# A change to a kernel

A Trainium2 kernel in raw Bass. Each change is traced through the code before it is run; then its result is given, and at the end why.

## The inputs

From the reference program:

~~~python
kernel_name = 'mk_adj_preln_d1_adj_r2_df2ebb'
_drawn_inputs = setup_inputs
def setup_inputs(seed: int=0):
    np.random.seed(seed)
    _w = jnp.asarray
    def _rec_inputs():
        import jax
        import jax.numpy as jnp
        _gk = jax.random.key(seed)
        x = -0.0001538 + 1 * jax.random.normal(jax.random.fold_in(_gk, 1), (32, 256, 384), jnp.float32)
        _a = jax.random.bernoulli(jax.random.fold_in(_gk, 2), 0.0625, (32, 256, 256))
        _a = jnp.logical_or(_a, jnp.eye(256, dtype=bool))
        adj = _a
        return (x, adj)
    x, adj = _rec_inputs()
    def _L0_gnn_setup():
        import jax, jax.numpy as jnp
        import numpy as np
        B, S, H = (4, 1024, 384)
        NUM_HEADS = 6
        HEAD_SIZE = H // NUM_HEADS
        NEG = -9000000000000000.0
        def _heads(x):
            b, s, _ = x.shape
            return x.reshape(b, s, NUM_HEADS, HEAD_SIZE).transpose(0, 2, 1, 3)
        key = jax.random.key(seed)
        ks = jax.random.split(key, 10)
        seq_inputs = jax.random.normal(ks[0], (B, S, H), dtype=jnp.float32)
        gm = jax.random.randint(ks[1], (B, S, S), 0, 2) > 0
        graph_mask = gm | jnp.eye(S, dtype=bool)[None]
        sc = 1.0 / np.sqrt(H)
        Wq = jax.random.normal(ks[2], (H, H), dtype=jnp.float32) * sc
        bq = jnp.zeros((H,), dtype=jnp.float32)
        Wk = jax.random.normal(ks[3], (H, H), dtype=jnp.float32) * sc
        bk = jnp.zeros((H,), dtype=jnp.float32)
        Wv = jax.random.normal(ks[4], (H, H), dtype=jnp.float32) * sc
        bv = jnp.zeros((H,), dtype=jnp.float32)
        Wf = jax.random.normal(ks[5], (H, H), dtype=jnp.float32) * sc
        bf = jnp.zeros((H,), dtype=jnp.float32)
        return {'seq_inputs': seq_inputs, 'Wq': Wq, 'bq': bq, 'Wk': Wk, 'bk': bk, 'Wv': Wv, 'bv': bv, 'Wf': Wf, 'bf': bf, 'graph_mask': graph_mask}
    _L0_gnn_all = _L0_gnn_setup()
    _L0_gnn_in = {k: v for k, v in _L0_gnn_all.items() if k in ('Wq', 'bq', 'Wk', 'bk', 'Wv', 'bv', 'Wf', 'bf')}
    del _L0_gnn_all
    return {'x': x, 'adj': adj, 'L0_gnn_Wq': _L0_gnn_in['Wq'], 'L0_gnn_bq': _L0_gnn_in['bq'], 'L0_gnn_Wk': _L0_gnn_in['Wk'], 'L0_gnn_bk': _L0_gnn_in['bk'], 'L0_gnn_Wv': _L0_gnn_in['Wv'], 'L0_gnn_bv': _L0_gnn_in['bv'], 'L0_gnn_Wf': _L0_gnn_in['Wf'], 'L0_gnn_bf': _L0_gnn_in['bf']}
def setup_inputs(seed=0):
    import zlib
    import numpy as np
    out = dict(_drawn_inputs(seed))
    spreads = {'L0_gnn_bq': (0.0, 0.8),
     'L0_gnn_bk': (0.0, 0.8),
     'L0_gnn_bv': (0.0, 0.1),
     'L0_gnn_bf': (0.0, 0.1)}
    factors = {}
    for name, (base, spread) in spreads.items():
        noise = np.random.default_rng([zlib.crc32(name.encode()), seed]).standard_normal(out[name].shape)
        drawn = base * np.exp(spread * noise) if base else spread * noise
        out[name] = jnp.asarray(drawn.astype(out[name].dtype))
    for name, factor in factors.items():
        out[name] = (out[name] * factor).astype(out[name].dtype)
    return out
~~~

## The kernel

This version passes the check below.

~~~python
import math
from contextlib import ExitStack
import concourse.bass as bass
from concourse import mybir
F32 = mybir.dt.float32
F16 = mybir.dt.float16
I32 = mybir.dt.int32
ALU = mybir.AluOpType
ACT = mybir.ActivationFunctionType
AX_X = mybir.AxisListType.X
P = 128
HEADS = 6
EPS = 1e-5
NEG = -9000000000000000.0
H_SCALE = 2.0 ** 10
P_SCALE = 2.0 ** 14
P_RAISE = math.log(P_SCALE)
TOP = 2.0 ** 14
LEAST = 2.0 ** -60
LEAST_QK = 2.0 ** -10
W_COL = (0, 1, 4)
EXPONENT = 0x7F800000
WARM_UPS = 22
WARM_UPS_MORE = 14
FAR = 3.0e38
RING = 4
def gnn_attention(nc, x, adj, Wq, bq, Wk, bk, Wv, bv, Wf, bf, out):
    B, S, H = x.shape
    D = H // HEADS
    C = H // P
    QT = S // P
    V1 = D + 1
    UNITS = QT * C
    GROUPS = UNITS // 2
    LAG = 4
    assert D * 2 == P and QT == 2 and C == 3 and B % 2 == 0
    ctx = ExitStack()
    with ctx:
        def sb(name, shape, dt):
            return ctx.enter_context(nc.sbuf_tensor(name, shape, dt))
        def bank(name):
            return ctx.enter_context(nc.psum_tensor(name, [P, 512], F32))
        def sem(name):
            return ctx.enter_context(nc.semaphore(name))
        w_raw = sb("w_raw", [P, 4, C, H], F32)
        w_hi = sb("w_hi", [P, 4, C, H], F16)
        w_lo = sb("w_lo", [P, 4, C, H], F16)
        qk_bias = sb("qk_bias", [P, 2, C], F32)
        qk_bias_s = sb("qk_bias_s", [P, 2, C], F32)
        bv_col = sb("bv_col", [P, C], F32)
        bv_wide = sb("bv_wide", [P, C, P], F32)
        bf_row = sb("bf_row", [1, H], F32)
        ones_row = sb("ones_row", [1, P], F32)
        bf_full = sb("bf_full", [P, H], F32)
        zeros = sb("zeros", [P, P], F32)
        ident = sb("ident", [P, P], F32)
        half = sb("half", [P, QT], F32)
        p_raise = sb("p_raise", [P, 1], F32)
        peak = sb("peak", [P, 6], F32)
        peak_all = sb("peak_all", [P, 6], F32)
        qkv_bound = sb("qkv_bound", [P, 6], F32)
        qkv_scale = sb("qkv_scale", [P, 6], F32)
        qkv_unscale = sb("qkv_unscale", [P, 6], F32)
        f_bound = sb("f_bound", [P, 1], F32)
        f_scale = sb("f_scale", [P, 1], F32)
        f_unscale = sb("f_unscale", [P, 1], F32)
        qkv_ratio = sb("qkv_ratio", [P, 3], F32)
        logit_product = sb("logit_product", [P, 2], F32)
        logit_unscale = sb("logit_unscale", [P, 1], F32)
        mask_scale = sb("mask_scale", [P, 1], F32)
        out_unscale = sb("out_unscale", [P, 1], F32)
        x_in = [sb(f"x_in{p}", [P, QT, H], F32) for p in range(RING)]
        adj_in = [sb(f"adj_in{p}", [P, QT, S], adj.dtype) for p in range(2)]
        residual = [sb(f"residual{p}", [P, QT, H], F32) for p in range(RING)]
        mask = [sb(f"mask{p}", [P, QT, S], F32) for p in range(2)]
        stats = sb("stats", [P, QT, 6], F32)
        mean_var = sb("mean_var", [P, QT, 2], F32)
        var_s = sb("var_s", [P, QT], F32)
        neg_mean = sb("neg_mean", [P, QT], F32)
        rstd = sb("rstd", [P, QT], F32)
        normed = sb("normed", [P, QT, H], F32)
        h_hi = [sb(f"h_hi{p}", [P, C, S], F16) for p in range(2)]
        h_lo = [sb(f"h_lo{p}", [P, C, S], F16) for p in range(2)]
        qk32 = [sb(f"qk32_{j}", [P, 2, S], F32) for j in range(C)]
        split = [[sb(f"split{p}_{j}", [P, 4, S], F16) for j in range(C)] for p in range(2)]
        v_hi = [sb(f"v_hi{p}", [P, QT, HEADS, V1], F16) for p in range(2)]
        v_lo = [sb(f"v_lo{p}", [P, QT, HEADS, D], F16) for p in range(2)]
        logits = [sb(f"logits{u}", [P, 2, S], F32) for u in range(3)]
        least = [sb(f"least{u}", [P, 2], F32) for u in range(3)]
        raised = [sb(f"raised{u}", [P, 2], F32) for u in range(3)]
        probs = [sb(f"probs{u}", [P, 2, S], F32) for u in range(3)]
        p_rows = [sb(f"p_rows{u}", [P, 2, 2, S], F16) for u in range(UNITS)]
        p_cols = [sb(f"p_cols{u}", [P, 2, 2, QT, P], F16) for u in range(UNITS)]
        inv_sum = [sb(f"inv_sum{t}", [P, HEADS], F32) for t in range(QT)]
        context = [sb(f"context{t}", [P, HEADS, D], F32) for t in range(QT)]
        ct_hi = [sb(f"ct_hi{t}", [P, C, P], F16) for t in range(QT)]
        ct_lo = [sb(f"ct_lo{t}", [P, C, P], F16) for t in range(QT)]
        result = [sb(f"result{t}", [P, H], F32) for t in range(QT)]
        score_bank = [bank("scores0"), bank("scores1")]
        peak_bank = bank("peaks")
        ctx_bank = bank("ctx")
        ring = [bank(f"ring{n}") for n in range(4)]
        R_HT = ring[0:2]
        R_QK = [ring[0], ring[3], ring[2]]
        R_V = [ring[3], ring[2]]
        R_CT = [ring[1], ring[0]]
        R_OUT = [ring[1], ring[3]]
        ctx_ps = ctx_bank[:, 0:HEADS * V1].rearrange("p (h d) -> p h d", h=HEADS)
        w_in = [sem(f"w_in{n}") for n in range(4)]
        small_in = sem("small_in")
        x_loaded = [sem(f"x_loaded{p}") for p in range(RING)]
        adj_loaded = [sem(f"adj_loaded{p}") for p in range(2)]
        p_placed = [sem(f"p_placed{u}") for u in range(UNITS)]
        out_stored = [sem(f"out_stored{t}") for t in range(QT)]
        dve_chain = sem("dve_chain")
        pool_const = sem("pool_const")
        peak_ready = sem("peak_ready")
        peaks_spread = sem("peaks_spread")
        peaks_joined = sem("peaks_joined")
        pool_chain = sem("pool_chain")
        scales_ready = sem("scales_ready")
        factors_ready = sem("factors_ready")
        wide_ready = sem("wide_ready")
        table_loaded = sem("table_loaded")
        w_hi_ready = sem("w_hi_ready")
        w_lo_ready = sem("w_lo_ready")
        bias_ps_ready = sem("bias_ps_ready")
        bf_ready = sem("bf_ready")
        ones_ready = sem("ones_ready")
        moments = sem("moments")
        var_ready = sem("var_ready")
        rstd_ready = sem("rstd_ready")
        norm_ready = sem("norm_ready")
        mask_ready = sem("mask_ready")
        residual_ready = sem("residual_ready")
        ht_ready = sem("ht_ready")
        h_hi_ready = sem("h_hi_ready")
        h_lo_ready = sem("h_lo_ready")
        qk_ready = sem("qk_ready")
        qk32_ready = sem("qk32_ready")
        qk_hi_ready = sem("qk_hi_ready")
        qk_lo_ready = sem("qk_lo_ready")
        v_ready = sem("v_ready")
        v_hi_ready = sem("v_hi_ready")
        v_lo_ready = sem("v_lo_ready")
        scores_ready = sem("scores_ready")
        logits_ready = sem("logits_ready")
        probs_ready = sem("probs_ready")
        raised_ready = sem("raised_ready")
        p_hi_ready = sem("p_hi_ready")
        p_lo_ready = sem("p_lo_ready")
        ctx_ready = sem("ctx_ready")
        inv_ready = sem("inv_ready")
        context_ready = sem("context_ready")
        ct_ready = sem("ct_ready")
        ct_hi_ready = sem("ct_hi_ready")
        ct_lo_ready = sem("ct_lo_ready")
        out_ready = sem("out_ready")
        result_ready = sem("result_ready")
        class Batch:
            def __init__(self, k):
                self.k, self.parity, self.slot = k, k % 2, k % RING
            def __add__(self, n):
                return Batch(self.k + n)
            def exists(self):
                return 0 <= self.k < B
            def count(self, per, extra=0):
                return self.k * per + extra
            def dma_count(self, buffers):
                return (self.k // buffers + 1) * 16
        def wait(eng, s, value):
            if value > 0:
                eng.wait_ge(s, value)
        def pair(j):
            return slice(j * P, (j + 1) * P)
        def w_scale(n):
            return f_scale[:, 0:1] if n == 3 else qkv_scale[:, W_COL[n]:W_COL[n] + 1]
        def cycles(cycle):
            for k in range(0, B + 2):
                cycle(Batch(k))
        x_v = x.rearrange("b (t p) h -> b p t h", p=P)
        adj_v = adj.rearrange("b (t p) k -> b p t k", p=P)
        out_v = out.rearrange("b (t p) h -> b t p h", p=P)
        block = ctx.enter_context(nc.Block())
        @block.sync
        def _(sp):
            def load_x(b):
                sp.dma_start(x_in[b.slot][:], x_v[b.k]).then_inc(x_loaded[b.slot], 16)
            def load_adj(b):
                sp.dma_start(adj_in[b.parity][:], adj_v[b.k]).then_inc(adj_loaded[b.parity], 16)
            def store(b, t):
                wait(sp, result_ready, b.count(2, t + 1))
                sp.dma_start(out_v[b.k, t], result[t][:]).then_inc(out_stored[t], 16)
            def transpose_probs(b, u):
                wait(sp, p_lo_ready, b.count(UNITS, u + 1))
                sp.dma_start_transpose(p_cols[u][:].rearrange("p w a s q -> p (w a s) q"),
                                       p_rows[u][:].rearrange("p w a k -> p (w a k)")).then_inc(p_placed[u], 16)
            def load_w(n, W):
                sp.dma_start(w_raw[:, n], W.rearrange("(c p) n -> p c n", p=P)).then_inc(w_in[n], 16)
            load_x(Batch(0))
            load_w(0, Wq)
            load_w(1, Wk)
            load_w(2, Wv)
            load_w(3, Wf)
            load_adj(Batch(0))
            for k in range(1, RING):
                load_x(Batch(k))
            load_adj(Batch(1))
            sp.wait_ge(mask_ready, 2)
            load_adj(Batch(2))
            def cycle(b):
                here, before, front = b.exists(), (b + -1).exists(), (b + 1).exists()
                if before:
                    transpose_probs(b + -1, 4)
                if (b + -2).exists():
                    store(b + -2, 0)
                if before:
                    transpose_probs(b + -1, 5)
                if here:
                    transpose_probs(b, 0)
                if (b + -2).exists():
                    store(b + -2, 1)
                if here and (b + 4).exists():
                    wait(sp, residual_ready, b.count(2, 2))
                    load_x(b + 4)
                if here:
                    transpose_probs(b, 1)
                if here:
                    transpose_probs(b, 2)
                if (b + 3).exists() and front:
                    wait(sp, mask_ready, (b + 1).count(2, 2))
                    load_adj(b + 3)
                if here:
                    transpose_probs(b, 3)
            cycles(cycle)
            for t in range(QT):
                sp.wait_ge(out_stored[t], 16 * (B + 1))
        @block.gpsimd
        def _(pool):
            def normalise(b):
                wait(pool, var_ready, b.count(2, 2))
                pool.tensor_tensor(rstd[:], var_s[:], half[:], ALU.pow).then_inc(rstd_ready, 1)
                pool.wait_ge(rstd_ready, b.count(1, 1))
                wait(pool, ht_ready, b.count(2, 0))
                for t in range(QT):
                    pool.tensor_scalar(normed[:, t], x_in[b.slot][:, t], neg_mean[:, t:t + 1],
                                       rstd[:, t:t + 1], ALU.add, ALU.mult).then_inc(norm_ready, 1)
            def make_mask(b):
                wait(pool, adj_loaded[b.parity], b.dma_count(2))
                wait(pool, logits_ready, (b + -1).count(2 * UNITS, 0))
                for t in range(QT):
                    pool.tensor_scalar(mask[b.parity][:, t], adj_in[b.parity][:, t], -1.0,
                                       mask_scale[:, 0:1], ALU.add, ALU.mult).then_inc(mask_ready, 1)
            def split_lo(b, j):
                wait(pool, qk_hi_ready, b.count(C, j + 1))
                pool.tensor_tensor(split[b.parity][j][:, 0:4:3, :], qk32[j][:], split[b.parity][j][:, 1:3, :],
                                   ALU.subtract).then_inc(qk_lo_ready, 1)
            def add_bias(b):
                wait(pool, x_loaded[b.slot], b.dma_count(RING))
                if (b + -RING).exists():
                    wait(pool, result_ready, (b + -RING).count(2, 2))
                for t in range(QT):
                    pool.tensor_tensor(residual[b.slot][:, t], x_in[b.slot][:, t], bf_full[:],
                                       ALU.add).then_inc(residual_ready, 1)
            def probs_lo(b, u):
                wait(pool, p_hi_ready, b.count(UNITS, u + 1))
                pool.tensor_tensor(p_rows[u][:, 1], probs[u % 3][:], p_rows[u][:, 0],
                                   ALU.subtract).then_inc(p_lo_ready, 1)
            pool.memset(ident[:], 0.0).then_inc(pool_const, 1)
            pool.memset(half[:], -0.5).then_inc(pool_const, 1)
            pool.memset(ones_row[:], 1.0).then_inc(pool_const, 1)
            pool.memset(p_raise[:], P_RAISE).then_inc(pool_const, 1)
            pool.wait_ge(pool_const, 4)
            pool.affine_select(out=ident[:], in_=ident[:], compare_op=ALU.not_equal, fill=1.0, base=0,
                               pattern=[[-1, P]], channel_multiplier=1).then_inc(pool_const, 1)
            normalise(Batch(0))
            def chained(count):
                pool.wait_ge(pool_chain, count)
            pool.wait_ge(small_in, 64)
            pool.wait_ge(scales_ready, 1)
            pool.tensor_tensor(qkv_ratio[:, 0:2], qkv_scale[:, 2:4], qkv_unscale[:, 0:2],
                               ALU.mult).then_inc(pool_chain, 1)
            pool.tensor_tensor(logit_product[:, 0:1], qkv_unscale[:, 2:3], qkv_unscale[:, 3:4],
                               ALU.mult).then_inc(pool_chain, 1)
            pool.tensor_tensor(logit_product[:, 1:2], qkv_scale[:, 2:3], qkv_scale[:, 3:4],
                               ALU.mult).then_inc(pool_chain, 1)
            for n in range(2):
                pool.tensor_scalar(qk_bias_s[:, n], qk_bias[:, n], qkv_scale[:, 2 + n:3 + n], None,
                                   ALU.mult).then_inc(factors_ready, 1)
            chained(3)
            pool.tensor_scalar(qkv_ratio[:, 0:2], qkv_ratio[:, 0:2], 1.0 / H_SCALE, None,
                               ALU.mult).then_inc(factors_ready, 1)
            pool.tensor_scalar(logit_unscale[:], logit_product[:, 0:1], -1.0 / D ** 0.5, None,
                               ALU.mult).then_inc(factors_ready, 1)
            pool.tensor_scalar(mask_scale[:], logit_product[:, 1:2], -NEG * D ** 0.5, None,
                               ALU.mult).then_inc(factors_ready, 1)
            pool.wait_ge(factors_ready, 5)
            make_mask(Batch(0))
            split_lo(Batch(0), 0)
            normalise(Batch(1))
            split_lo(Batch(0), 1)
            split_lo(Batch(0), 2)
            pool.wait_ge(bf_ready, 1)
            add_bias(Batch(0))
            def cycle(b):
                here, before, front = b.exists(), (b + -1).exists(), (b + 1).exists()
                if before:
                    probs_lo(b + -1, 5)
                if (b + 2).exists():
                    normalise(b + 2)
                if here:
                    probs_lo(b, 0)
                if front:
                    make_mask(b + 1)
                if here:
                    probs_lo(b, 1)
                if front:
                    split_lo(b + 1, 0)
                if here:
                    probs_lo(b, 2)
                if front:
                    split_lo(b + 1, 1)
                if here:
                    probs_lo(b, 3)
                if front:
                    add_bias(b + 1)
                if here:
                    probs_lo(b, 4)
                if front:
                    split_lo(b + 1, 2)
            cycles(cycle)
        @block.scalar
        def _(act):
            def exps(b, u):
                wait(act, p_lo_ready, b.count(UNITS, u - 2))
                wait(act, logits_ready, b.count(2 * UNITS, 2 * u + 2))
                act.activation(raised[u % 3][:], least[u % 3][:], ACT.Identity,
                               bias=p_raise[:, 0:1]).then_inc(raised_ready, 1)
                wait(act, raised_ready, b.count(UNITS, u + 1))
                for a in range(2):
                    act.activation(probs[u % 3][:, a], logits[u % 3][:, a], ACT.Exp,
                                   bias=raised[u % 3][:, a:a + 1], scale=-1.0).then_inc(probs_ready, 1)
            def probs_hi(b, u):
                wait(act, probs_ready, b.count(2 * UNITS, 2 * u + 2))
                act.activation(p_rows[u][:, 0], probs[u % 3][:], ACT.Copy).then_inc(p_hi_ready, 1)
            def h_hi_part(b):
                for n, (c0, c1, src) in enumerate(((0, 2, R_HT[0]), (2, 3, R_HT[1]))):
                    wait(act, ht_ready, b.count(2, n + 1))
                    act.activation(h_hi[b.parity][:, c0:c1].rearrange("p c s -> p (c s)"),
                                   src[:, 0:(c1 - c0) * S], ACT.Relu).then_inc(h_hi_ready, 1)
            def qk_full(b, j):
                wait(act, qk_ready, b.count(C, j + 1))
                for n in range(2):
                    act.activation(qk32[j][:, n], R_QK[j][:, n * S:(n + 1) * S], ACT.Identity,
                                   bias=qk_bias_s[:, n, j:j + 1], scale=qkv_ratio[:, n:n + 1])\
                       .then_inc(qk32_ready, 1)
            def v_hi_part(b, t):
                wait(act, v_ready, b.count(2, t + 1))
                act.activation(v_hi[b.parity][:, t, :, 0:D], R_V[t][:, 0:H].rearrange("p (h d) -> p h d", d=D),
                               ACT.Copy, scale=qkv_ratio[:, 2:3]).then_inc(v_hi_ready, 1)
            def context_hi(b, t):
                wait(act, ct_ready, b.count(2, t + 1))
                act.activation(ct_hi[t][:].rearrange("p c q -> p (c q)"), R_CT[t][:, 0:H],
                               ACT.Copy).then_inc(ct_hi_ready, 1)
            def weights_hi(n, cols=slice(0, H)):
                act.activation(w_hi[:, n, :, cols], w_raw[:, n, :, cols], ACT.Copy,
                               scale=w_scale(n)).then_inc(w_hi_ready, 1)
            def load_column(dst, src):
                act.dma_start(dst, src.rearrange("(c p) -> p c", p=P),
                              allow_slow_non_contiguous=True).then_inc(small_in, 16)
            load_column(qk_bias[:, 0], bq)
            load_column(qk_bias[:, 1], bk)
            load_column(bv_col[:], bv)
            act.dma_start(bf_row[:], bf.rearrange("(a n) -> a n", a=1)).then_inc(small_in, 16)
            act.wait_ge(dve_chain, 1)
            act.wait_ge(pool_const, 5)
            act.activation(bv_wide[:, 0], zeros[:], ACT.Exp).then_inc(table_loaded, 1)
            act.wait_ge(table_loaded, 1)
            h_hi_part(Batch(0))
            act.wait_ge(scales_ready, 1)
            for j in range(C):
                for n in range(2):
                    weights_hi(n, pair(j))
            act.wait_ge(factors_ready, 5)
            qk_full(Batch(0), 0)
            act.wait_ge(small_in, 64)
            for c in range(C):
                act.activation(bv_wide[:, c], zeros[:], ACT.Identity,
                               bias=bv_col[:, c:c + 1]).then_inc(wide_ready, 1)
            qk_full(Batch(0), 1)
            qk_full(Batch(0), 2)
            act.wait_ge(bias_ps_ready, 1)
            act.activation(bf_full[:], ctx_bank[:, 0:H], ACT.Copy).then_inc(bf_ready, 1)
            act.wait_ge(scales_ready, 2)
            weights_hi(2)
            def cycle(b):
                here, before, front = b.exists(), (b + -1).exists(), (b + 1).exists()
                if front:
                    h_hi_part(b + 1)
                if here:
                    exps(b, 0)
                    probs_hi(b, 0)
                if here:
                    if b.k != 0:
                        v_hi_part(b, 1)
                    exps(b, 1)
                    probs_hi(b, 1)
                if b.k == 0:
                    v_hi_part(b, 0)
                    v_hi_part(b, 1)
                if front:
                    qk_full(b + 1, 0)
                if before:
                    context_hi(b + -1, 0)
                if here:
                    exps(b, 2)
                    probs_hi(b, 2)
                if front:
                    qk_full(b + 1, 1)
                if here:
                    exps(b, 3)
                    probs_hi(b, 3)
                if front:
                    qk_full(b + 1, 2)
                if here:
                    exps(b, 4)
                    probs_hi(b, 4)
                if b.k == 0:
                    act.wait_ge(scales_ready, 3)
                    weights_hi(3)
                if before:
                    context_hi(b + -1, 1)
                if here:
                    exps(b, 5)
                    probs_hi(b, 5)
                if front:
                    v_hi_part(b + 1, 0)
            cycles(cycle)
        @block.vector
        def _(dve):
            chain = [0]
            def step(*instructions):
                for i in instructions:
                    i.then_inc(dve_chain, 1)
                chain[0] += len(instructions)
                dve.wait_ge(dve_chain, chain[0])
            def mask_and_max(b, u):
                t, j = u // C, u % C
                wait(dve, scores_ready, b.count(GROUPS, u // 2 + 1))
                if u == 0:
                    wait(dve, mask_ready, b.count(2, 2))
                wait(dve, probs_ready, b.count(2 * UNITS, 2 * u - 4))
                for a in range(2):
                    dve.tensor_tensor_reduce(
                        out=logits[u % 3][:, a], in0=score_bank[a][:, u % 2 * S:(u % 2 + 1) * S],
                        in1=mask[b.parity][:, t], scale=logit_unscale[:, 0:1], scalar=FAR,
                        op0=ALU.add, op1=ALU.min, accum_out=least[u % 3][:, a:a + 1]).then_inc(logits_ready, 1)
            def h_lo_part(b):
                for n, (c0, c1, src) in enumerate(((0, 2, R_HT[0]), (2, 3, R_HT[1]))):
                    wait(dve, h_hi_ready, b.count(2, n + 1))
                    dve.scalar_tensor_tensor(
                        out=h_lo[b.parity][:, c0:c1].rearrange("p c s -> p (c s)"), in0=src[:, 0:(c1 - c0) * S],
                        scalar=0.0, in1=h_hi[b.parity][:, c0:c1].rearrange("p c s -> p (c s)"),
                        op0=ALU.max, op1=ALU.subtract).then_inc(h_lo_ready, 1)
            def qk_hi_part(b, j):
                wait(dve, qk32_ready, b.count(2 * C, 2 * j + 2))
                dve.tensor_copy(split[b.parity][j][:, 1:3], qk32[j][:]).then_inc(qk_hi_ready, 1)
            def v_lo_part(b, t):
                wait(dve, v_hi_ready, b.count(2, t + 1))
                dve.scalar_tensor_tensor(
                    out=v_lo[b.parity][:, t], in0=R_V[t][:, 0:H].rearrange("p (h d) -> p h d", d=D),
                    scalar=qkv_ratio[:, 2:3], in1=v_hi[b.parity][:, t, :, 0:D],
                    op0=ALU.mult, op1=ALU.subtract).then_inc(v_lo_ready, 1)
            def divide(b, t):
                wait(dve, ctx_ready, b.count(UNITS, C * (t + 1)))
                dve.reciprocal(inv_sum[t][:], ctx_ps[:, :, D]).then_inc(inv_ready, 1)
                dve.wait_ge(inv_ready, b.count(2, t + 1))
                dve.tensor_tensor(context[t][:], ctx_ps[:, :, 0:D],
                                  inv_sum[t][:].unsqueeze(2).to_broadcast([P, HEADS, D]),
                                  ALU.mult).then_inc(context_ready, 1)
            def context_lo(b, t):
                wait(dve, ct_hi_ready, b.count(2, t + 1))
                dve.tensor_tensor(ct_lo[t][:].rearrange("p c q -> p (c q)"), R_CT[t][:, 0:H],
                                  ct_hi[t][:].rearrange("p c q -> p (c q)"),
                                  ALU.subtract).then_inc(ct_lo_ready, 1)
            def finish(b, t):
                wait(dve, out_ready, b.count(2, t + 1))
                wait(dve, residual_ready, b.count(2, t + 1))
                wait(dve, out_stored[t], b.count(16, 16))
                dve.scalar_tensor_tensor(out=result[t][:], in0=R_OUT[t][:, 0:H], scalar=out_unscale[:, 0:1],
                                         in1=residual[b.slot][:, t], op0=ALU.mult,
                                         op1=ALU.add).then_inc(result_ready, 1)
            def layer_stats(b, parts):
                if 0 in parts:
                    wait(dve, x_loaded[b.slot], b.dma_count(RING))
                for t in parts:
                    dve.bn_stats(out=stats[:, t], in_=x_in[b.slot][:, t]).then_inc(moments, 1)
                if 1 not in parts:
                    return
                for t in range(QT):
                    dve.wait_ge(moments, b.count(4, t + 1))
                    dve.bn_aggr(out=mean_var[:, t], in_=stats[:, t]).then_inc(moments, 1)
                dve.wait_ge(moments, b.count(4, 4))
                wait(dve, norm_ready, b.count(2, 0))
                dve.tensor_scalar(var_s[:], mean_var[:, :, 1], EPS, H_SCALE ** -2, ALU.add,
                                  ALU.mult).then_inc(var_ready, 1)
                dve.tensor_scalar(neg_mean[:], mean_var[:, :, 0], -1.0, None,
                                  ALU.mult).then_inc(var_ready, 1)
            def weight_peak(n, out):
                dve.wait_ge(w_in[n], 16)
                dve.tensor_reduce(out, w_raw[:, n].rearrange("p c n -> p (c n)"), AX_X, ALU.max,
                                  apply_absolute_value=True).then_inc(peak_ready, 1)
            def powers(cols, bounds, scales, unscales, nth):
                step(dve.tensor_scalar(bounds[:, cols].bitcast(I32), bounds[:, cols].bitcast(I32), EXPONENT, None,
                                       ALU.bitwise_and))
                step(dve.tensor_scalar(unscales[:, cols], bounds[:, cols], 1.0 / TOP, None, ALU.mult))
                dve.reciprocal(scales[:, cols], unscales[:, cols]).then_inc(scales_ready, 1)
                dve.wait_ge(scales_ready, nth)
            def join_peaks(spread, cols, nth):
                dve.wait_ge(peaks_spread, nth)
                n = cols.stop - cols.start
                dve.tensor_reduce(peak_all[:, cols], spread[:, 0:n * P].rearrange("p (n q) -> p n q", n=n), AX_X,
                                  ALU.max).then_inc(peaks_joined, 1)
                dve.wait_ge(peaks_joined, nth)
            def weights_lo(n, nth, cols=slice(0, H)):
                dve.wait_ge(w_hi_ready, nth)
                dve.scalar_tensor_tensor(
                    out=w_lo[:, n, :, cols], in0=w_raw[:, n, :, cols], scalar=w_scale(n),
                    in1=w_hi[:, n, :, cols], op0=ALU.mult, op1=ALU.subtract).then_inc(w_lo_ready, 1)
            for t in range(QT):
                dve.sem_inc(out_stored[t], 16)
            step(dve.memset(zeros[:], 0.0))
            for p in range(2):
                dve.memset(v_hi[p][:, :, :, D:V1], 1.0).then_inc(ones_ready, 1)
            layer_stats(Batch(0), (0, 1))
            weight_peak(0, peak[:, 0:1])
            weight_peak(1, peak[:, 1:2])
            dve.wait_ge(small_in, 64)
            for n in range(2):
                dve.tensor_reduce(peak[:, 2 + n:3 + n], qk_bias[:, n], AX_X, ALU.max,
                                  apply_absolute_value=True).then_inc(peak_ready, 1)
            join_peaks(peak_bank, slice(0, 4), 1)
            step(dve.tensor_scalar(qkv_bound[:, 0:2], peak_all[:, 0:2], LEAST, None, ALU.max),
                 dve.scalar_tensor_tensor(out=qkv_bound[:, 2:4], in0=peak_all[:, 0:2], scalar=float(H),
                                          in1=peak_all[:, 2:4], op0=ALU.mult, op1=ALU.add))
            step(dve.tensor_scalar(qkv_bound[:, 2:4], qkv_bound[:, 2:4], LEAST_QK, None, ALU.max))
            powers(slice(0, 4), qkv_bound, qkv_scale, qkv_unscale, 1)
            h_lo_part(Batch(0))
            for j in range(C):
                for n in range(2):
                    weights_lo(n, 2 * j + n + 1, pair(j))
            qk_hi_part(Batch(0), 0)
            layer_stats(Batch(1), (0, 1))
            qk_hi_part(Batch(0), 1)
            weight_peak(2, peak[:, 4:5])
            qk_hi_part(Batch(0), 2)
            join_peaks(peak_bank, slice(4, 5), 2)
            step(dve.tensor_scalar(qkv_bound[:, 4:5], peak_all[:, 4:5], LEAST, None, ALU.max),
                 dve.tensor_scalar(qkv_bound[:, 5:6], peak_all[:, 4:5], float(H), LEAST, ALU.mult, ALU.max))
            powers(slice(4, 6), qkv_bound, qkv_scale, qkv_unscale, 2)
            step(dve.scalar_tensor_tensor(out=qkv_ratio[:, 2:3], in0=qkv_scale[:, 5:6], scalar=1.0 / H_SCALE,
                                          in1=qkv_unscale[:, 4:5], op0=ALU.mult, op1=ALU.mult))
            weights_lo(2, 7)
            def scale_output():
                join_peaks(ring[1], slice(5, 6), 3)
                step(dve.tensor_scalar(f_bound[:], peak_all[:, 5:6], LEAST, None, ALU.max))
                powers(slice(0, 1), f_bound, f_scale, f_unscale, 3)
                step(dve.tensor_tensor(out_unscale[:], qkv_unscale[:, 5:6], f_unscale[:], ALU.mult))
            def cycle(b):
                here, before, front = b.exists(), (b + -1).exists(), (b + 1).exists()
                if here:
                    mask_and_max(b, 0)
                if before:
                    divide(b + -1, 0)
                if front:
                    h_lo_part(b + 1)
                if here:
                    mask_and_max(b, 1)
                if b.k == 0:
                    v_lo_part(b, 0)
                if here:
                    v_lo_part(b, 1)
                if (b + -2).exists():
                    finish(b + -2, 1)
                if b.k == 0:
                    weight_peak(3, peak[:, 5:6])
                    layer_stats(b + 2, (0, 1))
                if here:
                    mask_and_max(b, 2)
                if front:
                    qk_hi_part(b + 1, 0)
                if before:
                    context_lo(b + -1, 0)
                if here:
                    mask_and_max(b, 3)
                if before:
                    divide(b + -1, 1)
                if front:
                    qk_hi_part(b + 1, 1)
                if (b + 3).exists():
                    layer_stats(b + 3, (0,))
                if b.k == 0:
                    scale_output()
                if here:
                    mask_and_max(b, 4)
                if front:
                    qk_hi_part(b + 1, 2)
                if (b + 3).exists():
                    layer_stats(b + 3, (1,))
                if here:
                    mask_and_max(b, 5)
                if b.k == 0:
                    weights_lo(3, 8)
                if before:
                    finish(b + -1, 0)
                    context_lo(b + -1, 1)
                if front:
                    v_lo_part(b + 1, 0)
            cycles(cycle)
        @block.tensor
        def _(pe):
            def three(out_ap, a_hi, a_lo, m_hi, m_lo, first, last):
                pe.matmul(out_ap, a_hi, m_hi, start=first, stop=False)
                pe.matmul(out_ap, a_hi, m_lo, start=False, stop=False)
                return pe.matmul(out_ap, a_lo, m_hi, start=False, stop=last)
            def transpose_h(b):
                for t in range(QT):
                    wait(pe, norm_ready, b.count(2, t + 1))
                for n, (c0, c1, dst) in enumerate(((0, 2, R_HT[0]), (2, 3, R_HT[1]))):
                    if (b + -3).exists():
                        if n == 0:
                            wait(pe, ct_lo_ready, (b + -3).count(2, 2))
                        else:
                            wait(pe, result_ready, (b + -3).count(2, 1))
                    for c in range(c0, c1):
                        for t in range(QT):
                            o = (c - c0) * S + t * P
                            mm = pe.transpose(dst[:, o:o + P], normed[:, t, c * P:(c + 1) * P], ident[:])
                    mm.then_inc(ht_ready, 1)
            def project_qk(b, j, parts=(0, 1)):
                if j == 0:
                    wait(pe, h_lo_ready, b.count(2, 2))
                if j == 1 and (b + -3).exists():
                    wait(pe, result_ready, (b + -3).count(2, 2))
                elif j == 1 and (b + -1).exists():
                    wait(pe, v_lo_ready, (b + -1).count(2, 1))
                if j == 2 and (b + -1).exists():
                    wait(pe, v_lo_ready, (b + -1).count(2, 2))
                for n in parts:
                    if not (b + -1).exists():
                        pe.wait_ge(w_lo_ready, 2 * j + n + 1)
                    for c in range(C):
                        col = pair(j)
                        mm = three(R_QK[j][:, n * S:(n + 1) * S], w_hi[:, n, c, col], w_lo[:, n, c, col],
                                   h_hi[b.parity][:, c], h_lo[b.parity][:, c], c == 0, c == C - 1)
                if 1 in parts:
                    mm.then_inc(qk_ready, 1)
            def project_v(b, t, chunks=range(C)):
                if not (b + -1).exists():
                    pe.wait_ge(w_lo_ready, 7)
                    pe.wait_ge(ones_ready, 2)
                if 0 in chunks:
                    wait(pe, qk32_ready, b.count(2 * C, 4 + 2 * t))
                for c in chunks:
                    tok = slice(t * P, (t + 1) * P)
                    mm = three(R_V[t][:, 0:H], h_hi[b.parity][:, c, tok], h_lo[b.parity][:, c, tok],
                               w_hi[:, 2, c], w_lo[:, 2, c], c == 0, c == C - 1)
                if C - 1 in chunks:
                    mm.then_inc(v_ready, 1)
            def scores(b, g):
                for u in (2 * g, 2 * g + 1):
                    if u < C:
                        wait(pe, qk_hi_ready, b.count(C, u + 1))
                        wait(pe, qk_lo_ready, b.count(C, u + 1))
                wait(pe, logits_ready, b.count(2 * UNITS, 4 * g))
                for u in (2 * g, 2 * g + 1):
                    t, tile = u // C, split[b.parity][u % C]
                    for n, (q, k) in enumerate(((1, 2), (1, 3), (0, 2))):
                        for a in range(2):
                            own = slice(D * a, D * a + D)
                            mm = pe.matmul(score_bank[a][:, u % 2 * S:(u % 2 + 1) * S],
                                           tile[own, q, t * P:(t + 1) * P], tile[own, k],
                                           start=(n == 0), stop=(n == 2))
                mm.then_inc(scores_ready, 1)
            def apply_probs(b, u):
                t, j = u // C, u % C
                wait(pe, p_placed[u], b.count(16, 16))
                if u == 0:
                    wait(pe, v_lo_ready, b.count(2, 2))
                if j == 0:
                    wait(pe, context_ready, b.count(2, t))
                for a in range(2):
                    h = 2 * j + a
                    for s in range(QT):
                        hi, lo = p_cols[u][:, 0, a, s], p_cols[u][:, 1, a, s]
                        vh, vl = v_hi[b.parity][:, s, h], v_lo[b.parity][:, s, h]
                        pe.matmul(ctx_ps[:, h], hi, vh, start=(s == 0), stop=False)
                        pe.matmul(ctx_ps[:, h, 0:D], hi, vl, start=False, stop=False)
                        mm = pe.matmul(ctx_ps[:, h], lo, vh, start=False, stop=(s == QT - 1))
                mm.then_inc(ctx_ready, 1)
            def transpose_context(b, t):
                wait(pe, context_ready, b.count(2, t + 1))
                if t == 0 and (b + -1).exists():
                    wait(pe, result_ready, (b + -1).count(2, 1))
                if t == 1 and (b + 2).exists():
                    wait(pe, qk32_ready, (b + 2).count(2 * C, 2))
                for c in range(C):
                    mm = pe.transpose(R_CT[t][:, c * P:(c + 1) * P],
                                      context[t][:, 2 * c:2 * c + 2].rearrange("p h d -> p (h d)"), ident[:])
                mm.then_inc(ct_ready, 1)
            def project_out(b, t):
                wait(pe, ct_lo_ready, b.count(2, t + 1))
                if t == 1 and (b + 2).exists():
                    wait(pe, v_lo_ready, (b + 2).count(2, 1))
                for c in range(C):
                    mm = three(R_OUT[t][:, 0:H], ct_hi[t][:, c], ct_lo[t][:, c],
                               w_hi[:, 3, c], w_lo[:, 3, c], c == 0, c == C - 1)
                mm.then_inc(out_ready, 1)
            pe.wait_ge(dve_chain, 1)
            for _ in range(WARM_UPS):
                pe.matmul(ring[2][:, 0:P], zeros[:], zeros[:], start=True, stop=True)
            def spread_peaks(bank, cols):
                for n in range(cols.start, cols.stop):
                    o = (n - cols.start) * P
                    mm = pe.transpose(bank[:, o:o + P], peak[:, n:n + 1].to_broadcast([P, P]), ident[:])
                mm.then_inc(peaks_spread, 1)
            pe.wait_ge(pool_const, 5)
            transpose_h(Batch(0))
            pe.wait_ge(peak_ready, 4)
            spread_peaks(peak_bank, slice(0, 4))
            for _ in range(WARM_UPS_MORE):
                pe.matmul(ring[2][:, 0:P], zeros[:], zeros[:], start=True, stop=True)
            for j in range(C):
                project_qk(Batch(0), j)
            pe.wait_ge(small_in, 64)
            pe.matmul(ctx_bank[:, 0:H], ones_row[:], bf_row[:], start=True, stop=False)
            pe.wait_ge(wide_ready, C)
            pe.wait_ge(w_in[3], 16)
            for c in range(C):
                mm = pe.matmul(ctx_bank[:, 0:H], bv_wide[:, c], w_raw[:, 3, c], start=False, stop=(c == C - 1))
            mm.then_inc(bias_ps_ready, 1)
            pe.wait_ge(peak_ready, 5)
            pe.wait_ge(peaks_joined, 1)
            spread_peaks(peak_bank, slice(4, 5))
            def cycle(b):
                here, before, front = b.exists(), (b + -1).exists(), (b + 1).exists()
                def attend(u):
                    if here and u % 2 == 0:
                        scores(b, u // 2)
                    if u < LAG:
                        if before:
                            apply_probs(b + -1, UNITS - LAG + u)
                    elif here:
                        apply_probs(b, u - LAG)
                attend(0)
                if front:
                    transpose_h(b + 1)
                if (b + -2).exists():
                    project_out(b + -2, 1)
                attend(1)
                if b.k == 0:
                    project_v(b, 0)
                    project_v(b, 1)
                if front:
                    project_qk(b + 1, 0)
                attend(2)
                if before:
                    transpose_context(b + -1, 0)
                if front:
                    project_qk(b + 1, 1)
                if b.k == 0:
                    pe.wait_ge(peak_ready, 6)
                    spread_peaks(ring[1], slice(5, 6))
                attend(3)
                if front:
                    project_qk(b + 1, 2)
                if b.k == 0:
                    pe.wait_ge(bf_ready, 1)
                attend(4)
                if b.k == 1:
                    pe.wait_ge(w_lo_ready, 8)
                if before:
                    project_out(b + -1, 0)
                if front:
                    project_v(b + 1, 0, (0,))
                attend(5)
                if before:
                    transpose_context(b + -1, 1)
                if front:
                    project_v(b + 1, 0, (1, 2))
                    project_v(b + 1, 1)
            cycles(cycle)
_INS = ['x', 'adj', 'L0_gnn_Wq', 'L0_gnn_bq', 'L0_gnn_Wk', 'L0_gnn_bk', 'L0_gnn_Wv', 'L0_gnn_bv',
        'L0_gnn_Wf', 'L0_gnn_bf']
def kernel(**inputs):
    import numpy as _np
    import concourse.bacc as _bacc
    from concourse import mybir as _mybir
    from concourse.bass_utils import run_bass_kernel_spmd as _run
    nc = _bacc.Bacc("TRN2", target_bir_lowering=False, num_devices=1)
    arrays, args = {}, []
    for name in _INS:
        a = _np.ascontiguousarray(inputs[name])
        arrays[f"in_{name}_dram"] = a
        args.append(nc.dram_tensor(f"in_{name}_dram", a.shape, _mybir.dt.from_np(a.dtype), kind="ExternalInput").ap())
    args.append(nc.dram_tensor("out_0_dram", inputs['x'].shape, F32, kind="ExternalOutput").ap())
    gnn_attention(nc, *args)
    r = _run(nc, [arrays], core_ids=[0])
    return r.results[0]["out_0_dram"]
~~~

## The check

Each version is built for the chip and then run in the instruction-level simulator with its race detector on. The run must end, and the outputs must be finite and agree with the reference within bounds. A version can fail by a data race, a semaphore race, a deadlock, NaN or inf, wrong values, a read of memory that it has not written, or a refusal by the build. The simulator fills memory that was never written with NaN and refuses most reads of bytes that still belong to an earlier tile.

## Change 1, to the kernel above

~~~diff
--- before.py
+++ after.py
@@ -79,8 +79,8 @@
         neg_mean = sb("neg_mean", [P, QT], F32)
         rstd = sb("rstd", [P, QT], F32)
         normed = sb("normed", [P, QT, H], F32)
-        h_hi = [sb(f"h_hi{p}", [P, C, S], F16) for p in range(2)]
-        h_lo = [sb(f"h_lo{p}", [P, C, S], F16) for p in range(2)]
+        h_rows = sb("h_rows", [P, 2, C, QT, P], F16)
+        h_cols = [sb(f"h_cols{p}", [P, 2, C, S], F16) for p in range(2)]
         qk32 = [sb(f"qk32_{j}", [P, 2, S], F32) for j in range(C)]
         split = [[sb(f"split{p}_{j}", [P, 4, S], F16) for j in range(C)] for p in range(2)]
         v_hi = [sb(f"v_hi{p}", [P, QT, HEADS, V1], F16) for p in range(2)]
@@ -136,6 +136,7 @@
         ht_ready = sem("ht_ready")
         h_hi_ready = sem("h_hi_ready")
         h_lo_ready = sem("h_lo_ready")
+        h_placed = sem("h_placed")
         qk_ready = sem("qk_ready")
         qk32_ready = sem("qk32_ready")
         qk_hi_ready = sem("qk_hi_ready")
@@ -175,6 +176,7 @@
             return slice(j * P, (j + 1) * P)
         def w_scale(n):
             return f_scale[:, 0:1] if n == 3 else qkv_scale[:, W_COL[n]:W_COL[n] + 1]
+        BY_PE = 2
         def cycles(cycle):
             for k in range(0, B + 2):
                 cycle(Batch(k))
@@ -195,6 +197,10 @@
                 wait(sp, p_lo_ready, b.count(UNITS, u + 1))
                 sp.dma_start_transpose(p_cols[u][:].rearrange("p w a s q -> p (w a s) q"),
                                        p_rows[u][:].rearrange("p w a k -> p (w a k)")).then_inc(p_placed[u], 16)
+            def transpose_h(b):
+                wait(sp, h_lo_ready, b.count(2, 2))
+                sp.dma_start_transpose(h_cols[b.parity][:].rearrange("p w c (t k) -> p (w c t) k", k=P),
+                                       h_rows[:].rearrange("p w c t n -> p (w c t n)")).then_inc(h_placed, 16)
             def load_w(n, W):
                 sp.dma_start(w_raw[:, n], W.rearrange("(c p) n -> p c n", p=P)).then_inc(w_in[n], 16)
             load_x(Batch(0))
@@ -225,6 +231,8 @@
                     load_x(b + 4)
                 if here:
                     transpose_probs(b, 1)
+                if (b + 2).exists():
+                    transpose_h(b + 2)
                 if here:
                     transpose_probs(b, 2)
                 if (b + 3).exists() and front:
@@ -241,7 +249,7 @@
                 wait(pool, var_ready, b.count(2, 2))
                 pool.tensor_tensor(rstd[:], var_s[:], half[:], ALU.pow).then_inc(rstd_ready, 1)
                 pool.wait_ge(rstd_ready, b.count(1, 1))
-                wait(pool, ht_ready, b.count(2, 0))
+                wait(pool, ht_ready if b.k <= BY_PE else h_lo_ready, b.count(2, 0))
                 for t in range(QT):
                     pool.tensor_scalar(normed[:, t], x_in[b.slot][:, t], neg_mean[:, t:t + 1],
                                        rstd[:, t:t + 1], ALU.add, ALU.mult).then_inc(norm_ready, 1)
@@ -346,8 +354,14 @@
             def h_hi_part(b):
                 for n, (c0, c1, src) in enumerate(((0, 2, R_HT[0]), (2, 3, R_HT[1]))):
                     wait(act, ht_ready, b.count(2, n + 1))
-                    act.activation(h_hi[b.parity][:, c0:c1].rearrange("p c s -> p (c s)"),
+                    act.activation(h_cols[b.parity][:, 0, c0:c1].rearrange("p c s -> p (c s)"),
                                    src[:, 0:(c1 - c0) * S], ACT.Relu).then_inc(h_hi_ready, 1)
+            def h_hi_rows(b):
+                wait(act, h_placed, (b.k - BY_PE) * 16)
+                for t in range(QT):
+                    wait(act, norm_ready, b.count(2, t + 1))
+                    act.activation(h_rows[:, 0, :, t], normed[:, t].rearrange("p (c n) -> p c n", n=P),
+                                   ACT.Relu).then_inc(h_hi_ready, 1)
             def qk_full(b, j):
                 wait(act, qk_ready, b.count(C, j + 1))
                 for n in range(2):
@@ -395,8 +409,6 @@
             weights_hi(2)
             def cycle(b):
                 here, before, front = b.exists(), (b + -1).exists(), (b + 1).exists()
-                if front:
-                    h_hi_part(b + 1)
                 if here:
                     exps(b, 0)
                     probs_hi(b, 0)
@@ -410,6 +422,8 @@
                     v_hi_part(b, 1)
                 if front:
                     qk_full(b + 1, 0)
+                if (b + 2).exists():
+                    h_hi_rows(b + 2)
                 if before:
                     context_hi(b + -1, 0)
                 if here:
@@ -459,9 +473,15 @@
                 for n, (c0, c1, src) in enumerate(((0, 2, R_HT[0]), (2, 3, R_HT[1]))):
                     wait(dve, h_hi_ready, b.count(2, n + 1))
                     dve.scalar_tensor_tensor(
-                        out=h_lo[b.parity][:, c0:c1].rearrange("p c s -> p (c s)"), in0=src[:, 0:(c1 - c0) * S],
-                        scalar=0.0, in1=h_hi[b.parity][:, c0:c1].rearrange("p c s -> p (c s)"),
+                        out=h_cols[b.parity][:, 1, c0:c1].rearrange("p c s -> p (c s)"), in0=src[:, 0:(c1 - c0) * S],
+                        scalar=0.0, in1=h_cols[b.parity][:, 0, c0:c1].rearrange("p c s -> p (c s)"),
                         op0=ALU.max, op1=ALU.subtract).then_inc(h_lo_ready, 1)
+            def h_lo_rows(b):
+                for t in range(QT):
+                    wait(dve, h_hi_ready, b.count(2, t + 1))
+                    dve.scalar_tensor_tensor(
+                        out=h_rows[:, 1, :, t], in0=normed[:, t].rearrange("p (c n) -> p c n", n=P),
+                        scalar=0.0, in1=h_rows[:, 0, :, t], op0=ALU.max, op1=ALU.subtract).then_inc(h_lo_ready, 1)
             def qk_hi_part(b, j):
                 wait(dve, qk32_ready, b.count(2 * C, 2 * j + 2))
                 dve.tensor_copy(split[b.parity][j][:, 1:3], qk32[j][:]).then_inc(qk_hi_ready, 1)
@@ -572,8 +592,6 @@
                     mask_and_max(b, 0)
                 if before:
                     divide(b + -1, 0)
-                if front:
-                    h_lo_part(b + 1)
                 if here:
                     mask_and_max(b, 1)
                 if b.k == 0:
@@ -591,6 +609,8 @@
                     qk_hi_part(b + 1, 0)
                 if before:
                     context_lo(b + -1, 0)
+                if (b + 2).exists():
+                    h_lo_rows(b + 2)
                 if here:
                     mask_and_max(b, 3)
                 if before:
@@ -627,19 +647,18 @@
                 for t in range(QT):
                     wait(pe, norm_ready, b.count(2, t + 1))
                 for n, (c0, c1, dst) in enumerate(((0, 2, R_HT[0]), (2, 3, R_HT[1]))):
-                    if (b + -3).exists():
-                        if n == 0:
-                            wait(pe, ct_lo_ready, (b + -3).count(2, 2))
-                        else:
-                            wait(pe, result_ready, (b + -3).count(2, 1))
                     for c in range(c0, c1):
                         for t in range(QT):
                             o = (c - c0) * S + t * P
                             mm = pe.transpose(dst[:, o:o + P], normed[:, t, c * P:(c + 1) * P], ident[:])
                     mm.then_inc(ht_ready, 1)
             def project_qk(b, j, parts=(0, 1)):
-                if j == 0:
+                if j == 0 and b.k < BY_PE:
                     wait(pe, h_lo_ready, b.count(2, 2))
+                elif j == 0:
+                    wait(pe, h_placed, (b.k - BY_PE + 1) * 16)
+                if j == 0 and (b + -3).exists():
+                    wait(pe, ct_lo_ready, (b + -3).count(2, 2))
                 if j == 1 and (b + -3).exists():
                     wait(pe, result_ready, (b + -3).count(2, 2))
                 elif j == 1 and (b + -1).exists():
@@ -652,7 +671,7 @@
                     for c in range(C):
                         col = pair(j)
                         mm = three(R_QK[j][:, n * S:(n + 1) * S], w_hi[:, n, c, col], w_lo[:, n, c, col],
-                                   h_hi[b.parity][:, c], h_lo[b.parity][:, c], c == 0, c == C - 1)
+                                   h_cols[b.parity][:, 0, c], h_cols[b.parity][:, 1, c], c == 0, c == C - 1)
                 if 1 in parts:
                     mm.then_inc(qk_ready, 1)
             def project_v(b, t, chunks=range(C)):
@@ -663,7 +682,7 @@
                     wait(pe, qk32_ready, b.count(2 * C, 4 + 2 * t))
                 for c in chunks:
                     tok = slice(t * P, (t + 1) * P)
-                    mm = three(R_V[t][:, 0:H], h_hi[b.parity][:, c, tok], h_lo[b.parity][:, c, tok],
+                    mm = three(R_V[t][:, 0:H], h_cols[b.parity][:, 0, c, tok], h_cols[b.parity][:, 1, c, tok],
                                w_hi[:, 2, c], w_lo[:, 2, c], c == 0, c == C - 1)
                 if C - 1 in chunks:
                     mm.then_inc(v_ready, 1)
@@ -753,8 +772,6 @@
                     elif here:
                         apply_probs(b, u - LAG)
                 attend(0)
-                if front:
-                    transpose_h(b + 1)
                 if (b + -2).exists():
                     project_out(b + -2, 1)
                 attend(1)
~~~

### Trace

**Step 1. The diff, hunk by hunk.**
- SBUF: `h_hi`/`h_lo` (two F16 pairs) become `h_rows` `[P,2,C,QT,P]` (one copy) and `h_cols` `[P,2,C,S]` (two copies).
- New semaphore `h_placed`; new constant `BY_PE = 2`.
- SP: new `transpose_h(b)`, `h_rows` to `h_cols`, called in the cycle for b+2.
- Pool: `normalise` waits on `ht_ready` if `b.k <= BY_PE`, else on `h_lo_ready`, at `b.count(2, 0)`.
- ACT: `h_hi_part` writes `h_cols[..][:, 0]`; new `h_hi_rows`; the cycle loses `h_hi_part(b + 1)` and gains `h_hi_rows(b + 2)`.
- DVE: `h_lo_part` is retargeted; new `h_lo_rows`; the cycle loses `h_lo_part(b + 1)` and gains `h_lo_rows(b + 2)`.
- PE: `transpose_h` loses its two bank waits (`ct_lo_ready`, `result_ready` for b-3); `project_qk` gains a branch on `BY_PE` and a `ct_lo_ready` wait; the matmul operands are renamed; the cycle loses `transpose_h(b + 1)`.

**Step 2. Space and semaphores.** The h tiles went from 4 × 1536 = 6144 bytes per partition to 3072 + 2 × 3072 = 9216. The large tiles sum roughly as: weights 36864, x and residual 24576, masks and adj 5120, normed 3072, h 9216, qk32 and split 18432, v 6192, logits and probs 12288, p_rows and p_cols 24576, context, ct and result 9216, constants about 6200. That is about 156 KB, under the roughly 208 KiB usable. One semaphore more, with fewer than a hundred in use, fits in the 256 on the core, of which some are reserved.

**Step 3. Is the new DMA transpose legal?** It is issued from SP, in F16, over 128 partitions, into SBUF. The Trainium skill's DMA page asks for a hardware-generated queue, a 2-byte dtype, a partition dimension that is a multiple of 16, and an SBUF destination. The source flattens to 2·3·2·128 = 1536 columns; the destination view is `p (w c t) k` = 12 blocks of 128. Source order (w, c, t, n) matches destination blocks (w, c, t). All transposes come from SP, so only one transposing stream exists. The shapes agree.

**Step 4. New operands on ACT and DVE.** `h_hi_rows` reads `normed[:, t]` as `[P, 3, 128]` and writes `h_rows[:, 0, :, t]`, also `[P, 3, 128]`. `h_lo_rows` uses the same shapes with both SBUF inputs starting at partition 0. No PSUM write is involved, so no narrow PSUM write appears.

**Step 5. Who produces h for each batch?** Batch 0: PE `transpose_h(Batch(0))`, ACT `h_hi_part(Batch(0))` and DVE `h_lo_part(Batch(0))` all stand in the prologues. Batches 2 and up: cycles k ≥ 0 call the rows helpers and the SP transpose for b+2, so the first is batch 2. Batch 1: question, does any call remain? The constant `BY_PE = 2` says that batches 0 and 1 go through PE. The old producer was cycle 0's `transpose_h(b + 1)`, `h_hi_part(b + 1)`, `h_lo_part(b + 1)`. All three are deleted. The prologue of PE goes from `transpose_h(Batch(0))` to `peak_ready`, the warm-ups, `project_qk(Batch(0), j)`, the bias matmuls and `spread_peaks`; no hunk adds a `Batch(1)` call there. ACT's prologue ends with `weights_hi(2)`, DVE's with `weights_lo(2, 7)`. Neither has a Batch(1) call for h. So batch 1 has no producer of `h_cols[1]`.

**Step 6. Semaphore values that follow.** After the prologues: `ht_ready` = 2, `h_hi_ready` = 2, `h_lo_ready` = 2. No other line increments `ht_ready` now, so it remains 2 for the whole run.

**Step 7. Pool.** `normalise(Batch(1))` waits for `ht_ready >= 2`, which is met, and brings `norm_ready` to 4. Cycle 0 begins with `normalise(b + 2)` = batch 2: `b.k <= BY_PE` holds for 2, so the wait is `ht_ready >= 4`. The value stays at 2. Pool stops here, before `probs_lo(b, 0)`, and `p_lo_ready` remains 0.

**Step 8. PE.** Cycle 0: `scores(0, 0)`; `attend(1)` applies nothing; `project_v(0, 0)` and `project_v(0, 1)` need `w_lo_ready` 7 and `qk32_ready` 4 and 6, all from the prologues. Then `project_qk(b + 1, 0)`: `j == 0 and b.k < BY_PE` is true for k = 1, so it waits for `h_lo_ready >= 4`.

Could `h_lo_rows(Batch(2))` supply the missing counts? It waits for `h_hi_ready >= 5` first. `h_hi_rows(Batch(2))` would wait for `norm_ready >= 5` before raising it, and Pool is stopped at 4. Even with both increments, `h_hi_ready` would be only 4. The counts cannot be reached.

**Step 9. The other engines.** ACT does units 0 and 1 of batch 0 and both V parts, then `qk_full(b + 1, 0)` waits for `qk_ready >= 4`, which PE would have to give; it is 3. DVE passes `mask_and_max` 0 and 1, both `v_lo_part`s, `weight_peak(3)` and `layer_stats(b + 2)` (whose `norm_ready >= 4` is met), then `mask_and_max(b, 2)` waits for `scores_ready >= 2`. That needs `attend(2)` on PE, beyond the blocked project. SP waits at `transpose_probs(0, 0)` for `p_lo_ready >= 1`. All five are stopped.

**Step 10. Anything earlier?** Up to that point the executed work is the old work with renamed operands. The lost bank waits in `transpose_h` applied only when b-3 exists, which batch 0 never met. `h_cols[0]` plane 0 is written by ACT and read by DVE after `h_hi_ready` 1 and 2; PE reads after `h_lo_ready` 2, and each `h_lo_part` wait covers the plane it subtracts. The deleted transposes of batch 1 remove accesses to ring[0] and ring[1] and add none. `spread_peaks(ring[1], ...)` is never reached. No read of unwritten `h_cols[1]` occurs, since PE blocks before it. The rows path, with its single `h_rows` buffer and `h_placed` counts, never runs.

**Step 11. Weighing.** The missing batch 1 producers are certain on every schedule: Pool stays on `ht_ready >= 4`, PE on `h_lo_ready >= 4`. No race or unwritten read comes before them, and the new operands look buildable. The forecast is a deadlock in cycle 0.

Verdict before the run: it deadlocks (chance of passing: 2 in 100).

### Result

The version deadlocked.

~~~text
DeadlockException: Deadlock detected!
simulate(): machine quiescent with 69 timeline(s) still parked — deadlock:
  core 0 I-1850: parked on SemWait { wait: SyncWait { sync_type: semaphore, id: 144, ant_name: Some("qk_ready"), wait_mode: sem_ge_imm, wait_value: Some(4), wait_reg: None }, receive_overhead_ns: 8 }
  core 0 I-4165: parked on SemWait { wait: SyncWait { sync_type: semaphore, id: 151, ant_name: Some("scores_ready"), wait_mode: sem_ge_imm, wait_value: Some(2), wait_reg: None }, receive_overhead_ns: 7 }
[cut]
~~~

## Trying a fix

Steps 5 and 9 found it: batch 1 has no producer. I-1850 is ScalarE's `qk_ready` wait for 4, I-4165 VectorE's `scores_ready` wait for 2; the other timelines are cut. Cycle 0 must regain batch 1's three calls, guarded by `BY_PE`.

~~~diff
--- before.py
+++ after.py
@@ -410,4 +410,6 @@
             def cycle(b):
                 here, before, front = b.exists(), (b + -1).exists(), (b + 1).exists()
+                if b.k + 1 < BY_PE:
+                    h_hi_part(b + 1)
                 if here:
                     exps(b, 0)
@@ -593,4 +595,6 @@
                 if before:
                     divide(b + -1, 0)
+                if b.k + 1 < BY_PE:
+                    h_lo_part(b + 1)
                 if here:
                     mask_and_max(b, 1)
@@ -773,4 +777,6 @@
                         apply_probs(b, u - LAG)
                 attend(0)
+                if b.k + 1 < BY_PE:
+                    transpose_h(b + 1)
                 if (b + -2).exists():
                     project_out(b + -2, 1)
~~~

The three calls bring `ht_ready`, `h_hi_ready` and `h_lo_ready` to 4, which frees `normalise(Batch(2))` and `project_qk(Batch(1), 0)`. The risk is the row path, which now runs first. Its counts fit: batch 2 lifts `h_lo_ready` to 6 and `h_placed` to 16. `h_rows` is rewritten only after `h_placed`, and `h_cols` after `v_lo_part` of the batch two before. Bank `ring[0]` stays ordered through `ct_lo_ready`. A pass is likely. Chance of passing: 88 in 100.

The patched version passed the check.

The run confirms that the three guarded calls end the deadlock and that the row path, which ran here for the first time, passes with its counts; the patched version was not run on a chip. It cures the fault: batch 1's h is really made, and the row path for batches 2 and up stays. Nothing of the change is given up. The three hunks were tested only together.

## Why change 1 failed

The rule comes from the code: a wait for at least a count needs increments on its semaphore that add up to that count, and they must not themselves depend on the wait. Before the change, each cycle made h for the batch that it projected next, `b + 1`, so cycle 0 served batch 1. The row path starts at `b + 2`, and `BY_PE` leaves batch 1 to the old path. The Trainium skill's page on debugging hangs lists unsatisfiable semaphore waits as a cause, so a chip would hang too (not run).

The trace in hindsight. The deciding step is 5, which found batch 1 without a producer; steps 6 to 8 turned that into counts, and step 9 named both waits that the message prints. The patched version's pass settles, for the simulator, the doubts of steps 2 to 4 on space, the DMA transpose and the row operands, and also the row path and single `h_rows` buffer that step 10 left unexamined. The message as printed does not show the waits of PE, Pool and SP; those rest on the code.

To carry over. When a pipeline's producer is moved to a greater look-ahead, list for each early batch which call makes its data, and compare the increments left with the first cycle's wait values on each engine.
